# A change to a kernel

A Trainium2 kernel in Tile. Each change is traced through the code before it is run; then its result is given, and at the end why.

## The inputs

From the reference program:

~~~python
kernel_name = 'mk_adaln_d2_jaxref_r8_933be4'
~~~

The reference program's inputs, by name, type and shape:

~~~text
L0_attn_x: float32 [4, 1024, 128]
L0_attn_Wq: float32 [128, 128]
L0_attn_bq: float32 [128]
L0_attn_Wk: float32 [128, 128]
L0_attn_bk: float32 [128]
L0_attn_Wv: float32 [128, 128]
L0_attn_bv: float32 [128]
L0_attn_Wo: float32 [128, 128]
L0_attn_bo: float32 [128]
L0_ffn_gate_w: float32 [16, 128]
L0_ffn_gate_bias: float32 [16]
L0_ffn_w1: float32 [16, 64, 128]
L0_ffn_w2: float32 [16, 128, 64]
L0_ffn_w3: float32 [16, 64, 128]
L0_ffn_ws1: float32 [64, 128]
L0_ffn_ws2: float32 [128, 64]
L0_ffn_ws3: float32 [64, 128]
L0_c: float32 [4, 128]
L0_wmod: float32 [128, 768]
L1_attn_w_qkv: float32 [384, 128]
L1_attn_w_out: float32 [128, 128]
L1_ffn_wqkv: float32 [2, 128, 1536]
L1_ffn_q_scale: float32 [2, 64]
L1_ffn_k_scale: float32 [2, 64]
L1_ffn_wo: float32 [2, 512, 128]
L1_ffn_ln_g: float32 [2, 128]
L1_ffn_ln_b: float32 [2, 128]
L1_ffn_w1: float32 [2, 128, 682]
L1_ffn_b1: float32 [2, 682]
L1_ffn_w2: float32 [2, 341, 128]
L1_ffn_b2: float32 [2, 128]
L1_c: float32 [4, 128]
L1_wmod: float32 [128, 768]
~~~

## The kernel

This version passes the check below. Parts that the changes do not touch are left out, as marked.

~~~python
from contextlib import ExitStack
import numpy as np
import concourse.bass as bass
import concourse.tile as tile
from concourse import mybir
from concourse._compat import with_exitstack
from concourse.masks import make_identity
F32 = mybir.dt.float32
BF16 = mybir.dt.bfloat16
AF = mybir.ActivationFunctionType
ALU = mybir.AluOpType
AX = mybir.AxisListType
PSUM = bass.MemoryType.PSUM
P = 128
B, N, D = 4, 1024, 128
NT = N // P
BLK = 512
NB = N // BLK
NEG = -1.0e30
H0 = 16
E, INTER, TOPK, NG, TOPG = 16, 64, 4, 4, 2
PREFIX = 16
HEADS, DH, DEPTH = 8, 64, 2
HID = 341
CH = (128, 128, 85)
V_BO, V_LG, V_LB, V_B1, V_B2, V_END = 0, 1, 3, 5, 17, 19
C1_END = 1360
R_BQ, R_BV, R_GB, R_QK, R_END = 0, 128, 256, 272, 272 + 2 * 2 * DH
def staggered(units):
    live = []
    for u in units:
        live.append(u)
        live = [x for x in live if next(x, u) is None]
    while live:
        live = [x for x in live if next(x, live) is None]
@with_exitstack
def adaln_blocks(ctx: ExitStack, tc: tile.TileContext, a: dict, out: bass.AP):
    nc = tc.nc
    pe, act, dve, pool = nc.tensor, nc.scalar, nc.vector, nc.gpsimd
    cp = ctx.enter_context(tc.tile_pool(name="const", bufs=1))
    res = ctx.enter_context(tc.tile_pool(name="res", bufs=1))
    def const(name, shape, dtype=F32):
        return cp.tile(shape, dtype, tag=name, name=name)
    def const0(name, shape):
        return c0.tile(shape, F32, tag=name, name=name)
    def bc(ap, shape):
        return ap.unsqueeze(len(ap.shape)).to_broadcast(shape)
    hp = ctx.enter_context(tc.tile_pool(name="hT", bufs=1))
    ctx0 = ctx.enter_context(ExitStack())
    c0 = ctx0.enter_context(tc.tile_pool(name="const0", bufs=1))
    xp = ctx0.enter_context(tc.tile_pool(name="xin", bufs=2))
    xin = []
    def load_x(b):
        t = xp.tile([P, NT, D], F32, tag="xin", name=f"xin{b}")
        nc.sync.dma_start(out=t, in_=a["x"][b * N : (b + 1) * N, :].rearrange("(t p) d -> p t d", p=P))
        xin.append(t)
# ... lines 57 to 71 left out
    hm16, hm4 = hm[:, 0:H0], hm[:, H0 : H0 + 4]
# ... lines 73 to 75 left out
    identb = const("identb", [P, P], BF16)
# ... lines 77 to 83 left out
    xT = [res.tile([P, N], F32, tag=f"xT{b}", name=f"xT{b}") for b in range(B)]
    mods = []
    with tc.tile_pool(name="modps", bufs=2, space=PSUM) as mp:
        sc = const("sc", [P, 2, B])
        act.activation(sc, cT, AF.Silu)
        for blk in range(2):
            ps = mp.tile([P, 6, B], F32, tag="mod", name=f"modps{blk}")
# ... lines 91 to 96 left out
            for j in (2, 5):
                sgn = cp.tile([P, B], F32, tag=f"sgn{blk}{j}", name=f"sgn{blk}{j}")
                dve.tensor_scalar(sgn, m[:, j, :], 0.0, 2.0, ALU.is_ge, ALU.mult)
                mag = cp.tile([P, B], F32, tag=f"mag{blk}{j}", name=f"mag{blk}{j}")
# ... lines 101 to 105 left out
    def layernorm(pp, wp, src, dst, scale, bias, name):
        mean = pp.tile([P, BLK], F32, tag="ln", name=f"mean_{name}")
        pe.matmul(mean, lhsT=avg, rhs=src, start=True, stop=True)
        xc = wp.tile([P, BLK], F32, tag="xc", name=f"xc_{name}")
        dve.tensor_tensor(xc, src, mean, ALU.subtract)
        sq = wp.tile([P, BLK], F32, tag="sq", name=f"sq_{name}")
        act.activation(sq, xc, AF.Square)
        yield
        var = pp.tile([P, BLK], F32, tag="ln", name=f"var_{name}")
        for i in range(4):
            pe.matmul(var[:, i : i + 1], lhsT=sq[:, i * P : (i + 1) * P], rhs=avg[:, 0:1], start=True, stop=True)
        sd = wp.tile([P, 4], F32, tag="sd", name=f"sd_{name}")
        act.activation(sd, var[:, 0:4], AF.Sqrt, bias=eps)
        dve.reciprocal(sd, sd)
        dg = wp.tile([P, 4, P], F32, tag="dg", name=f"dg_{name}")
# ... lines 121 to 123 left out
        rstd = pp.tile([P, BLK], F32, tag="ln", name=f"rstd_{name}")
# ... lines 125 to 127 left out
    def ln_all(src, jscale, jbias, m, pp, wp, name, before=None):
        hs = [hp.tile([P, N], F32, tag=f"hT{b}", name=f"{name}{b}") for b in range(B)]
        def units():
            for b in range(B):
                for k in range(NB):
                    s = slice(k * BLK, (k + 1) * BLK)
                    if before is not None:
                        before(b, k)
                    yield layernorm(
                        pp, wp, src[b][:, s], hs[b][:, s], m[:, jscale, b : b + 1], m[:, jbias, b : b + 1], f"{name}_{b}_{k}"
                    )
        staggered(units())
        return hs
    m = mods[0]
    with tc.tile_pool(name="p0", bufs=4, space=PSUM) as pp, tc.tile_pool(name="w0", bufs=3) as wp:
        def to_features(b, k):
            if k == 0 and b + 2 < B:
                load_x(b + 2)
            tp = pp.tile([P, BLK], F32, tag="tr", name=f"xtr_{b}_{k}")
            for i in range(4):
                pe.transpose(tp[:, i * P : (i + 1) * P], xin[b][:, 4 * k + i, :], ident)
            dve.tensor_copy(xT[b][:, k * BLK : (k + 1) * BLK], tp)
        hT = ln_all(xT, 1, 0, m, pp, wp, "h0", to_features)
# ... lines 151 to 164 left out
    wqkv1 = const("wqkv1", [P, 3, D])
    nc.scalar.dma_start(out=wqkv1, in_=a["wqkv1"])
    wout1 = const("wout1", [P, D])
# ... lines 168 to 183 left out
    with tc.tile_pool(name="mkp", bufs=1) as wp:
        mk32 = wp.tile([P, 2 * P], F32, tag="mk32", name="mk32")
        nc.sync.dma_start(out=mk32, in_=a["masks"])
        dve.tensor_copy(mk.rearrange("p i k -> p (i k)"), mk32)
        c32 = wp.tile([P, C1_END], F32, tag="c32", name="c32")
        nc.sync.dma_start(out=c32, in_=a["cb1"])
        dve.tensor_copy(cb1, c32)
    mks = cb1[:, 0:224].rearrange("p (v k) -> p v k", v=2)
    rk, eh, mt = cb1[:, 224:352], cb1[:, 352:480], cb1[:, 480:576]
    mt0 = cb1[:, 576:960].rearrange("p (c k) -> p c k", c=4)
    eg = cb1[:, 960:1216].rearrange("p (g k) -> p g k", g=2)
    rg, mg = cb1[:, 1216:1344], cb1[:, 1344:1360]
    s_attn = float((8.0**0.5) ** -0.25)
    with (
        tc.tile_pool(name="p1a", bufs=2, space=PSUM) as pqv,
        tc.tile_pool(name="p1b", bufs=2, space=PSUM) as pmid,
        tc.tile_pool(name="p1c", bufs=2, space=PSUM) as pctx,
        tc.tile_pool(name="w1a", bufs=3) as wp,
    ):
        gabo = const("gabo", [P, B])
        dve.tensor_scalar(gabo, m[:, 2, :], cols[:, V_BO : V_BO + 1], None, ALU.mult)
        def linear(b, k, qT, cps):
            nm = f"{b}_{k}"
            ps = pqv.tile([P, 4, 2, D], F32, tag="qv", name=f"qv_{nm}")
# ... lines 208 to 210 left out
            q = wp.tile([P, 4, D], F32, tag="q", name=f"q_{nm}")
            dve.tensor_tensor(q, ps[:, :, 0, :], rows[:, R_BQ : R_BQ + D].unsqueeze(1).to_broadcast([P, 4, D]), ALU.add)
            v = wp.tile([P, 4, D + 1], F32, tag="v", name=f"v_{nm}")
# ... lines 214 to 216 left out
            red = wp.tile([P, 4 * H0], F32, tag="red", name=f"red_{nm}")
# ... lines 218 to 221 left out
            sm = wp.tile([P, 4 * H0], F32, tag="sm", name=f"sm_{nm}")
# ... lines 223 to 225 left out
            ek = wp.tile([P, 4, D], F32, tag="ek", name=f"ek_{nm}")
            act.activation(ek, q, AF.Exp)
            yield
            tp = pmid.tile([P, BLK], F32, tag="mid", name=f"qtr_{nm}")
# ... lines 230 to 236 left out
            rs = wp.tile([P, 1], F32, tag="rs", name=f"rs_{b}")
            dve.reciprocal(rs, cps[:, D : D + 1])
            cx = wp.tile([P, H0, 8], F32, tag="cx", name=f"cx_{b}")
# ... lines 240 to 242 left out
            tp = pmid.tile([P, BLK], F32, tag="mid", name=f"cxtr_{b}")
            pe.transpose(tp[:, 0:P], cx.rearrange("p h e -> p (h e)"), ident)
            cxT = wp.tile([P, D], F32, tag="cxT", name=f"cxT_{b}")
            act.copy(cxT, tp[:, 0:P])
            yield
            mps = pmid.tile([P, BLK], F32, tag="mid", name=f"mps_{b}")
            pe.matmul(mps[:, 0:D], lhsT=cxT, rhs=wo0, start=True, stop=True)
            mo = wp.tile([P, D], F32, tag="mo", name=f"mo_{b}")
            act.copy(mo, mps[:, 0:D])
            yield
            for n in range(NB):
                s = slice(n * BLK, (n + 1) * BLK)
                ops = pmid.tile([P, BLK], F32, tag="mid", name=f"o0_{b}_{n}")
                pe.matmul(ops, lhsT=mo, rhs=qT[:, s], start=True, stop=True)
                og = wp.tile([P, BLK], F32, tag="og", name=f"og_{b}_{n}")
                act.activation(og, ops, AF.Identity, bias=gabo[:, b : b + 1], scale=m[:, 2, b : b + 1])
                pool.tensor_tensor(xT[b][:, s], xT[b][:, s], og, ALU.add)
        def linear_units():
            for b in range(B):
                qT = wp.tile([P, N], F32, tag="qT", name=f"qT0_{b}")
                cps = pctx.tile([P, D + 1], F32, tag="ctx", name=f"ctx_{b}")
                for k in range(NB):
                    yield linear(b, k, qT, cps)
        staggered(linear_units())
    with tc.tile_pool(name="p2", bufs=4, space=PSUM) as pp, tc.tile_pool(name="w2a", bufs=3) as wp:
        hT = ln_all(xT, 4, 3, m, pp, wp, "h1")
    with (
        tc.tile_pool(name="p3", bufs=1, space=PSUM) as pgate,
        tc.tile_pool(name="p4", bufs=2, space=PSUM) as pp,
        tc.tile_pool(name="p4y", bufs=1, space=PSUM) as py,
        tc.tile_pool(name="w3", bufs=2) as wr,
        tc.tile_pool(name="w4", bufs=3) as wp,
    ):
        triE = tri[:, 0 : E * E].unsqueeze(1).to_broadcast([P, NT, E * E])
        triG = tri[:, E * E :].unsqueeze(1).to_broadcast([P, NT, NG * NG])
        def rank(vals, n, tri_b, nm):
            own, other = vals.unsqueeze(3).to_broadcast([P, NT, n, n]), vals.unsqueeze(2).to_broadcast([P, NT, n, n])
            eq = wr.tile([P, NT, n, n], F32, tag=f"eq{n}", name=f"eq{n}_{nm}")
            gt = wr.tile([P, NT, n, n], F32, tag=f"gt{n}", name=f"gt{n}_{nm}")
# ... lines 282 to 287 left out
            r = wr.tile([P, NT, n], F32, tag=f"rank{n}", name=f"rank{n}_{nm}")
# ... lines 289 to 291 left out
        def route(b):
            lg = pgate.tile([P, NT, E], F32, tag="gate", name=f"gate_{b}")
            for t in range(NT):
                pe.matmul(lg[:, t, :], lhsT=hT[b][:, t * P : (t + 1) * P], rhs=wgate, start=True, stop=True)
            so = wr.tile([P, NT, E], F32, tag="so", name=f"so_{b}")
            act.activation(so, lg, AF.Sigmoid)
            sb = wr.tile([P, NT, E], F32, tag="sb", name=f"sb_{b}")
            dve.tensor_tensor(sb, so, rows[:, R_GB : R_GB + E].unsqueeze(1).to_broadcast([P, NT, E]), ALU.add)
            gm = wr.tile([P, NT, NG], F32, tag="gm", name=f"gm_{b}")
# ... lines 301 to 303 left out
            pen = wr.tile([P, NT, NG], F32, tag="pen", name=f"pen_{b}")
# ... lines 305 to 310 left out
            cb = wr.tile([P, NT, E], F32, tag="comb", name=f"comb{b}")
            dve.scalar_tensor_tensor(cb, re, float(TOPK), so, ALU.is_lt, ALU.mult)
            combs[b] = cb
        def experts(b, k, c, y):
# ... lines 315 to 320 left out
            h1 = pp.tile([P, BLK], F32, tag="h1", name=f"h1_{nm}")
            pe.matmul(h1[:r], lhsT=wa, rhs=hT[b][:, s], start=True, stop=True)
            h3 = pp.tile([P, BLK], F32, tag="h3", name=f"h3_{nm}")
            pe.matmul(h3[:r], lhsT=wb, rhs=hT[b][:, s], start=True, stop=True)
            u = wp.tile([P, BLK], F32, tag="u", name=f"u_{nm}")
            act.activation(u[:r], h1[:r], AF.Silu)
            g = wp.tile([P, BLK], F32, tag="g", name=f"g_{nm}")
            dve.tensor_tensor(g[:r], u[:r], h3[:r], ALU.mult)
            if not shared:
                ce = wp.tile([P, 4, 2, INTER], F32, tag="ce", name=f"ce_{nm}")
                w = combs[b][:, 4 * k : 4 * k + 4, 2 * c : 2 * c + 2]
                pool.tensor_copy(ce, bc(w, [P, 4, 2, INTER]))
                cw = pp.tile([P, BLK], F32, tag="cw", name=f"cw_{nm}")
# ... lines 334 to 340 left out
        def expert_units():
            route(0)
            for b in range(B):
                for k in range(NB):
                    if k == NB - 1 and b + 1 < B:
                        route(b + 1)
                    y = py.tile([P, BLK], F32, tag="y", name=f"y_{b}_{k}")
                    for c in range(E // 2 + 1):
                        yield experts(b, k, c, y)
# ... lines 350 to 352 left out
    with tc.tile_pool(name="p5", bufs=4, space=PSUM) as pp, tc.tile_pool(name="w5", bufs=3) as wp:
        hT = ln_all(xT, 1, 0, m, pp, wp, "h2")
    scale1 = float(1.0 / np.sqrt(np.float32(8.0)))
    KB = 32
    W3 = 3 * KB
    NC = N // KB
    with (
        tc.tile_pool(name="p6s", bufs=4, space=PSUM) as pS,
        tc.tile_pool(name="p6t", bufs=2, space=PSUM) as pT,
        tc.tile_pool(name="p6o", bufs=1, space=PSUM) as pO,
        tc.tile_pool(name="p6m", bufs=1, space=PSUM) as pM,
        tc.tile_pool(name="w6b", bufs=2) as wb,
        tc.tile_pool(name="w6", bufs=3) as wp,
    ):
        hm32, hm64 = hx[:, 0:32], hx[:, 32:96]
        def attend1(b):
            q1 = wb.tile([P, N], F32, tag="q", name=f"q1_{b}")
            kt = wb.tile([P, N], F32, tag="k", name=f"k1_{b}", bufs=1)
            kx = wb.tile([P, NC, 4, KB], F32, tag="kx", name=f"kx_{b}")
            kg = wb.tile([P, H0, PREFIX], F32, tag="kg", name=f"kg_{b}")
            nmt = wb.tile([P, N + 2 * KB], BF16, tag="nmt", name=f"nmt_{b}")
            pool.memset(nmt[:, N:], 0.0)
            for k in range(NB):
                s = slice(k * BLK, (k + 1) * BLK)
                qp = pM.tile([P, BLK], F32, tag="mid", name=f"qp_{b}_{k}")
                pe.matmul(qp, lhsT=wqkv1[:, 0, :], rhs=hT[b][:, s], start=True, stop=True)
                act.activation(q1[:, s], qp, AF.Copy, scale=scale1)
                kp = pM.tile([P, BLK], F32, tag="mid", name=f"kp_{b}_{k}")
                pe.matmul(kp, lhsT=wqkv1[:, 1, :], rhs=hT[b][:, s], start=True, stop=True)
                dve.tensor_copy(kt[:, s], kp)
                for i in range(4):
                    c0 = 16 * k + 4 * i
                    pool.tensor_tensor(
                        kx[:, c0 : c0 + 4],
                        kt[:, c0 * KB : (c0 + 4) * KB].rearrange("p (c k) -> p c k", k=KB).unsqueeze(2).to_broadcast([P, 4, 4, KB]),
                        hm4.unsqueeze(1).unsqueeze(3).to_broadcast([P, 4, 4, KB]),
                        ALU.mult,
                    )
                if k == 0:
                    pool.tensor_tensor(
                        kg, kt[:, 0:PREFIX].unsqueeze(1).to_broadcast([P, H0, PREFIX]), bc(hm16, [P, H0, PREFIX]), ALU.mult
                    )
            vp = pM.tile([P, D], F32, tag="mid", name=f"vgp_{b}")
            hr = wb.tile([P, 8, PREFIX], F32, tag="hrg", name=f"hrg_{b}")
            pool.tensor_copy(hr, hT[b][:, 0:PREFIX].unsqueeze(1).to_broadcast([P, 8, PREFIX]))
            pe.matmul(vp, lhsT=hr.rearrange("p h k -> p (h k)"), rhs=wqkv1[:, 2, :], start=True, stop=True)
            vg = wb.tile([P, 2, 64], F32, tag="vg", name=f"vg_{b}")
            dve.tensor_tensor(vg, vp.rearrange("p (g c) -> p g c", g=2), hm64.unsqueeze(1).to_broadcast([P, 2, 64]), ALU.mult)
            vbs, pts, pgs = {}, {}, {}
            HB = 256
            def values(t):
                hr = wp.tile([P, 4, 4, KB], F32, tag="hr", name=f"hr_{b}_{t}")
                pool.tensor_copy(hr, hT[b][:, t * P : (t + 1) * P].rearrange("p (c k) -> p c k", k=KB).unsqueeze(2).to_broadcast([P, 4, 4, KB]))
                vp = pM.tile([P, 4, D], F32, tag="mid", name=f"vp_{b}_{t}")
                for c in range(4):
                    pe.matmul(vp[:, c, :], lhsT=hr[:, c].rearrange("p h k -> p (h k)"), rhs=wqkv1[:, 2, :], start=True, stop=True)
                v = wp.tile([P, 16, 32], F32, tag="vb", name=f"vb_{b}_{t}", bufs=5)
                dve.tensor_tensor(v, vp.rearrange("p c (j e) -> p (c j) e", e=32), hm32.unsqueeze(1).to_broadcast([P, 16, 32]), ALU.mult)
                vbs[t] = v
            def maxima(t):
                nt = f"{b}_{t}"
                S = [pS.tile([P, 4, W3 + PREFIX], F32, tag="s", name=f"s_{nt}_{j}") for j in range(4)]
                for j in range(4):
                    pe.matmul(S[j], lhsT=identb, rhs=mks[:, min(t, 1), :].unsqueeze(1).to_broadcast([P, 4, W3 + PREFIX]), start=True, stop=False)
                for a in range(4):
                    i = 4 * t + a
                    lo = max(0, 2 - i)
                    for j in range(4):
                        rw = slice(32 * j, 32 * j + 32)
                        o = S[j][32 * a : 32 * a + 32, :, lo * KB : W3].rearrange("p h (c k) -> p h c k", k=KB)
                        pe.matmul(
                            o,
                            lhsT=q1[rw, i * KB : (i + 1) * KB],
                            rhs=kx[rw, i - 2 + lo : i + 1].rearrange("p c h k -> p h c k"),
                            start=False,
                            stop=False,
                        )
                for j in range(4):
                    rw = slice(32 * j, 32 * j + 32)
                    pe.matmul(S[j][:, :, W3:], lhsT=q1[rw, t * P : (t + 1) * P], rhs=kg[rw, 4 * j : 4 * j + 4, :], start=False, stop=True)
                mx = wp.tile([P, H0], F32, tag="mx", name=f"mx_{nt}")
                for j in range(4):
                    dve.tensor_reduce(mx[:, 4 * j : 4 * j + 4], S[j], AX.X, ALU.max, negate=True)
                nm = wp.tile([P, 4, 2, H0], BF16, tag="nm", name=f"nm_{nt}")
                mxb = mx.unsqueeze(1).to_broadcast([P, 4, H0])
                dve.tensor_copy(nm[:, :, 0, :], mxb)
                dve.tensor_tensor(nm[:, :, 1, :], mxb, nm[:, :, 0, :], ALU.subtract)
                tp = pM.tile([P, P], BF16, tag="mid", name=f"nmtr_{nt}")
                pe.transpose(tp, nm.rearrange("p r l h -> p (r l h)"), identb)
                act.copy(nmt[:, t * P : (t + 1) * P], tp)
            def weights(t):
                nt = f"{b}_{t}"
                for jp in (0, 2):
                    T = {}
                    for j in (jp, jp + 1):
                        rw = slice(32 * j, 32 * j + 32)
                        T[j] = pT.tile([P, 4, W3], F32, tag="t", name=f"t_{nt}_{j}")
                        if t == 0:
                            m0 = mt0[rw]
                        else:
                            m0 = mt[rw].unsqueeze(1).to_broadcast([32, 4, W3])
                        pe.matmul(T[j], lhsT=rk[rw], rhs=m0, start=True, stop=False)
                    for j in (jp, jp + 1):
                        rw = slice(32 * j, 32 * j + 32)
                        win = nmt[rw, t * P : t * P + W3]
                        win = bass.AP(tensor=win.tensor, offset=win.offset, ap=[win.ap[0], [KB, 4], [1, W3]])
                        pe.matmul(T[j], lhsT=eh[rw], rhs=win, start=False, stop=False)
                    for c in range(4):
                        q0 = (4 * t + c) * KB
                        w = min(W3, N - q0)
                        for j in (jp, jp + 1):
                            rw = slice(32 * j, 32 * j + 32)
                            pe.matmul(T[j][:, c, 0:w], lhsT=kx[rw, 4 * t + c].rearrange("p h k -> p (h k)"), rhs=q1[rw, q0 : q0 + w], start=False, stop=(c == 3))
                    for j in (jp, jp + 1):
                        pt = wp.tile([P, 4, W3], F32, tag="pt", name=f"pt_{nt}_{j}", bufs=20)
                        act.activation(pt, T[j], AF.Exp)
                        pts[t, j] = pt
            def prefix(m):
                s = slice(m * HB, (m + 1) * HB)
                G = pT.tile([P, 2, HB], F32, tag="t", name=f"g_{b}_{m}")
                for g in range(2):
                    pe.matmul(G[:, g, :], lhsT=kg[:, 8 * g : 8 * g + 8, :].rearrange("p h k -> p (h k)"), rhs=q1[:, s], start=True, stop=False)
                    pe.matmul(G[:, g, :], lhsT=eg[0:32, g, :], rhs=nmt[0:32, s], start=False, stop=(m > 0))
                    if m == 0:
                        pe.matmul(G[:, g, 0:PREFIX], lhsT=rg[0:PREFIX], rhs=mg[0:PREFIX], start=False, stop=True)
                pg = wp.tile([P, 2, HB], F32, tag="pg", name=f"pg_{b}_{m}", bufs=2)
                act.activation(pg, G, AF.Exp)
                pgs[m] = pg
            def outputs(m, os):
                O = pO.tile([P, 2, HB], F32, tag="o", name=f"o_{b}_{m}")
                at = (m % 2) * HB
                for x in range(2):
                    for g in range(2):
                        pe.matmul(O[64 * g : 64 * g + 64, x, :], lhsT=hm64 if x else vg[:, g, :], rhs=pgs[m][:, g, :], start=(x == 0), stop=False, skip_group_check=True)
                cs = [c for c in range(8 * m - 2, 8 * m + 8) if c >= 0]
                for c in cs:
                    lo, hi = max(c * KB, m * HB), min(c * KB + W3, (m + 1) * HB)
                    for x in range(2):
                        for j in range(4):
                            pe.matmul(
                                O[32 * j : 32 * j + 32, x, lo - m * HB : hi - m * HB],
                                lhsT=hm32 if x else vbs[c // 4][:, 4 * (c % 4) + j, :],
                                rhs=pts[c // 4, j][:, c % 4, lo - c * KB : hi - c * KB],
                                start=False,
                                stop=(c == cs[-1]),
                                skip_group_check=True,
                            )
                rs = wp.tile([P, HB], F32, tag="rs", name=f"rs_{b}_{m}", bufs=2)
                dve.reciprocal(rs, O[:, 1, :])
                dve.tensor_tensor(os[:, at : at + HB], O[:, 0, :], rs, ALU.mult)
            maxima(0)
            os = None
            for t in range(NT):
                if t + 1 < NT:
                    maxima(t + 1)
                values(t)
                weights(t)
                if t % 2 == 0:
                    continue
                m = t // 2
                if m % 2 == 0:
                    os = wb.tile([P, BLK], F32, tag="os", name=f"os_{b}_{t}")
                prefix(m)
                outputs(m, os)
                if m % 2 == 0:
                    continue
                k = m // 2
                s = slice(k * BLK, (k + 1) * BLK)
                yp = pM.tile([P, BLK], F32, tag="mid", name=f"y1_{b}_{k}")
                pe.matmul(yp, lhsT=wout1, rhs=os, start=True, stop=True)
                dve.scalar_tensor_tensor(xT[b][:, s], yp, mods[1][:, 2, b : b + 1], xT[b][:, s], ALU.mult, ALU.add)
        for b in range(B):
            attend1(b)
    with tc.tile_pool(name="p7", bufs=4, space=PSUM) as pp, tc.tile_pool(name="w7", bufs=3) as wp:
        yT = ln_all(xT, 4, 3, m, pp, wp, "h3")
    def shifted(wp, b, nm):
        h = wp.tile([P, N], F32, tag="hs", name=f"hs_{nm}")
        pool.memset(h[64:128, 0:1], 0.0)
        dve.tensor_copy(h[0:64, :], yT[b][0:64, :])
        dve.tensor_copy(h[64:128, 1:N], yT[b][64:128, 0 : N - 1])
        return h
    for l in range(DEPTH):
        wqkv, wo, w1l, w2l = wl[l]
        with (
            tc.tile_pool(name=f"p8s{l}", bufs=3, space=PSUM) as pscore,
            tc.tile_pool(name=f"p8m{l}", bufs=5, space=PSUM) as pmid,
            tc.tile_pool(name=f"w8t{l}", bufs=1) as wt,
            tc.tile_pool(name=f"w8r{l}", bufs=6) as ring,
            tc.tile_pool(name=f"w8{l}", bufs=2) as wp,
        ):
            ab = wt.tile([P, 2, NT, 2, DH], F32, tag="ab", name=f"ab_{l}")
# ... lines 544 to 555 left out
            def project(b, t, w, hs):
                nt = f"{l}_{b}_{t}_{w}"
                ps = pmid.tile([P, BLK], F32, tag="mid", name=f"qk_{nt}")
                pe.matmul(ps, lhsT=hs[:, t * P : (t + 1) * P], rhs=wqkv[:, w, :], start=True, stop=True)
                ph = ps.rearrange("p (h e) -> p h e", e=DH)
                sq = wp.tile([P, HEADS, DH], F32, tag="sq", name=f"sq_{nt}")
                act.activation(sq, ph, AF.Square)
                rn = wp.tile([P, HEADS], F32, tag="rn", name=f"rn_{nt}", bufs=4)
# ... lines 564 to 567 left out
                qn = wp.tile([P, HEADS, DH], F32, tag="qn", name=f"qn_{nt}", bufs=4)
                dve.tensor_tensor(qn, ph, bc(rn, [P, HEADS, DH]), ALU.mult)
                rb = wp.tile([P, HEADS, DH], F32, tag="rb", name=f"rb_{nt}", bufs=3)
# ... lines 571 to 579 left out
                tp = pmid.tile([P, BLK], F32, tag="mid", name=f"qktr_{nt}")
                for i in range(4):
                    pe.transpose(tp[:, i * P : (i + 1) * P], qf[:, i * P : (i + 1) * P], ident)
                o = ring.tile([P, 4, P], F32, tag=f"qk{w}", name=f"qkT_{nt}")
                act.copy(o.rearrange("p i q -> p (i q)"), tp)
                kept[b, t, w] = o
            def values(b, t, hs):
                nt = f"{l}_{b}_{t}"
                ps = pmid.tile([P, BLK], F32, tag="mid", name=f"v_{nt}")
                pe.matmul(ps, lhsT=hs[:, t * P : (t + 1) * P], rhs=wqkv[:, 2, :], start=True, stop=True)
                v = ring.tile([P, HEADS, DH + 1], F32, tag="v", name=f"vs_{nt}")
                pool.memset(v[:, :, DH : DH + 1], 1.0)
                act.copy(v[:, :, 0:DH], ps.rearrange("p (h e) -> p h e", e=DH))
                ve = ring.tile([P, HEADS, DH + 1], F32, tag="ve", name=f"ve_{nt}")
                pool.tensor_copy(ve[0:64], v[0:64])
                if t == 0:
                    pool.memset(ve[64:128], 0.0)
                else:
                    pool.tensor_copy(ve[64:128], kept[b, t - 1, "v"][64:128])
                kept[b, t, "v"], kept[b, t, "ve"] = v, ve
                yield
            def attend(b, t, j):
# ... lines 602 to 604 left out
                S = pscore.tile([P, 4, P], F32, tag="s", name=f"s_{nt}")
# ... lines 606 to 614 left out
                nmx = wp.tile([P, 4], F32, tag="nmx", name=f"nmx_{nt}", bufs=4)
                dve.tensor_reduce(nmx, S, AX.X, ALU.max)
                dve.tensor_scalar(nmx, nmx, -8.0, None, ALU.mult)
                pr = wp.tile([P, 4, P], F32, tag="pr", name=f"pr_{nt}", bufs=3)
# ... lines 619 to 622 left out
                tp = pmid.tile([P, BLK], F32, tag="mid", name=f"ptr_{nt}")
                for h in range(4):
                    pe.transpose(tp[:, h * P : (h + 1) * P], pr[:, h, :], ident)
                pt = wp.tile([P, 4, P], F32, tag="pt", name=f"pt_{nt}", bufs=3)
# ... lines 627 to 629 left out
                o = pmid.tile([P, BLK], F32, tag="mid", name=f"o_{nt}")
# ... lines 631 to 635 left out
                rs = wp.tile([P, 4, 1], F32, tag="rs", name=f"rs_{nt}", bufs=4)
                dve.reciprocal(rs, o[:, :, DH : DH + 1])
                if j == 0:
                    kept[b, t, "o"] = wp.tile([P, 4, 2, DH], F32, tag="on", name=f"on_{nt}", bufs=3)
# ... lines 640 to 644 left out
                tp = pmid.tile([P, BLK], F32, tag="mid", name=f"otr_{nt}")
# ... lines 646 to 648 left out
                if i == 0:
                    kept[b, "os"] = wp.tile([P, 4, BLK], F32, tag="os", name=f"os_{nt}")
# ... lines 651 to 656 left out
                yp = pmid.tile([P, BLK], F32, tag="mid", name=f"yp_{nt}")
# ... lines 658 to 676 left out
        with (
            tc.tile_pool(name=f"p9l{l}", bufs=2, space=PSUM) as pp,
            tc.tile_pool(name=f"p9{l}", bufs=2, space=PSUM) as pag,
            tc.tile_pool(name=f"w9h{l}", bufs=1) as whn,
            tc.tile_pool(name=f"w9{l}", bufs=3) as wp,
        ):
            hn = [whn.tile([P, N], F32, tag=f"hn{b}", name=f"hn{l}_{b}") for b in range(B)]
            def norm_units():
                for b in range(B):
                    hs = shifted(wp, b, f"m{l}_{b}")
                    for k in range(NB):
                        s = slice(k * BLK, (k + 1) * BLK)
                        lg, lb = cols[:, V_LG + l : V_LG + l + 1], cols[:, V_LB + l : V_LB + l + 1]
                        yield layernorm(pp, wp, hs[:, s], hn[b][:, s], lg, lb, f"m{l}_{b}_{k}")
            def mlp(b, k, j, r, y):
                s = slice(k * BLK, (k + 1) * BLK)
                nm = f"{l}_{b}_{k}_{j}"
                ap = pag.tile([P, BLK], F32, tag="a", name=f"a_{nm}")
                pe.matmul(ap[:r], lhsT=w1l[:, j * P : j * P + r], rhs=hn[b][:, s], start=True, stop=True)
                gp = pag.tile([P, BLK], F32, tag="g", name=f"gm_{nm}")
                pe.matmul(gp[:r], lhsT=w1l[:, HID + j * P : HID + j * P + r], rhs=hn[b][:, s], start=True, stop=True)
                ba, bg = V_B1 + 6 * l + j, V_B1 + 6 * l + 3 + j
                g = wp.tile([P, BLK], F32, tag="ge", name=f"ge_{nm}")
                act.activation(g[:r], gp[:r], AF.Gelu, bias=cols[:r, bg : bg + 1])
                u = wp.tile([P, BLK], F32, tag="um", name=f"um_{nm}")
# ... lines 702 to 706 left out
            def mlp_units():
                for b in range(B):
                    for k in range(NB):
                        y = pag.tile([P, BLK], F32, tag="y", name=f"ym{l}_{b}_{k}")
                        for j, r in enumerate(CH):
                            yield mlp(b, k, j, r, y)
            staggered(norm_units())
            staggered(mlp_units())
    with tc.tile_pool(name="p10", bufs=4, space=PSUM) as pp, tc.tile_pool(name="w10", bufs=3) as wp:
        for b in range(B):
            for k in range(NB):
                s = slice(k * BLK, (k + 1) * BLK)
                dve.scalar_tensor_tensor(xT[b][:, s], yT[b][:, s], m[:, 5, b : b + 1], xT[b][:, s], ALU.mult, ALU.add)
                tp = pp.tile([P, BLK], F32, tag="tr", name=f"otr_{b}_{k}")
                for i in range(4):
                    pe.transpose(tp[:, i * P : (i + 1) * P], xT[b][:, k * BLK + i * P : k * BLK + (i + 1) * P], ident)
                o = wp.tile([P, 4, D], F32, tag="o", name=f"out_{b}_{k}")
# ... lines 724 to 726 left out
def _masks():
    p = np.arange(P)[:, None]
    s = np.arange(P)[None, :]
    even = np.where(s < 64, s, s - 128)
    key = np.where(p < 64, even, s)
    out = []
    for first in (True, False):
        ok = (p >= key) & (p - key <= 64)
        if first:
            ok &= key >= 0
        out.append(np.where(ok, 0.0, NEG))
    return np.concatenate(out, 1).astype(np.float32)
# ... lines 739 to 764 left out
def _own_head():
    p = np.arange(P)[:, None]
    return np.concatenate([p // n == np.arange(w)[None, :] // 8 for n, w in ((32, 32), (16, 64))], 1).astype(np.float32)
def _head_masks():
    p = np.arange(P)[:, None]
    parts = [p // 8 == np.arange(H0)[None, :], (p // 8) % 4 == np.arange(4)[None, :]]
    return np.concatenate(parts, 1).astype(np.float32)
def _tri():
    parts = [(np.arange(n)[None, :] < np.arange(n)[:, None]).reshape(-1) for n in (E, NG)]
    return np.concatenate(parts)[None, :].astype(np.float32)
# ... lines 775 to 783 left out
    scale = base[None, :] ** power[:, None]
    scale = np.concatenate([scale, scale], -1)
# ... lines 786 to 838 left out
def kernel(**inputs):
# ... lines 840 to 843 left out
    aps = {
        k: nc.dram_tensor(f"in_{k}", list(v.shape), mybir.dt.from_np(v.dtype), kind="ExternalInput").ap() for k, v in arrays.items()
    }
    out = nc.dram_tensor("out_0", [B * N, D], F32, kind="ExternalOutput").ap()
# ... lines 848 to 852 left out
~~~

## The check

Each version is built for the chip and then run in the instruction-level simulator with its race detector on. The run must end, and the outputs must be finite and agree with the reference within bounds. A version can fail by a data race, a semaphore race, a deadlock, NaN or inf, wrong values, a read of memory that it has not written, or a refusal by the build. The simulator fills memory that was never written with NaN and refuses most reads of bytes that still belong to an earlier tile. Tile gives a tile its slot at its first write; tiles of one tag take their slots in the order in which the code first writes them, while other ready work may be reordered; a deadlock over slots is found when the kernel is built. The race detector takes semaphore waits and drains, with what follows from them, as order. Queue order serves between TensorE's matmuls and transposes, except in the row-tile case below; on another engine it does not order a compute instruction's write after an earlier compute instruction's read, whatever the distance. It also counts as data races, when nothing orders them, two engines on one PSUM bank and 32-partition quadrant, reads included; two matmuls from different row tiles of one tiling mode into one bank and quadrant; and two Pool instructions in which different Q7 cores both read or both write the same 16 partitions, the cores being counted from each operand's start partition. A wait on an engine's compute instruction covers its earlier compute instructions. Most reads of SBUF or PSUM bytes last written under another tensor's name are refused, padding included.

## Change 1, to the kernel above

~~~diff
--- before.py
+++ after.py
@@ -356,6 +356,7 @@
     KB = 32
     W3 = 3 * KB
     NC = N // KB
+    NG8 = B * NT
     with (
         tc.tile_pool(name="p6s", bufs=4, space=PSUM) as pS,
         tc.tile_pool(name="p6t", bufs=2, space=PSUM) as pT,
@@ -363,166 +364,189 @@
         tc.tile_pool(name="p6m", bufs=1, space=PSUM) as pM,
         tc.tile_pool(name="w6b", bufs=2) as wb,
         tc.tile_pool(name="w6", bufs=3) as wp,
+        tc.manual_schedule(engines={mybir.EngineType.PE}),
     ):
         hm32, hm64 = hx[:, 0:32], hx[:, 32:96]
-        def attend1(b):
-            q1 = wb.tile([P, N], F32, tag="q", name=f"q1_{b}")
-            kt = wb.tile([P, N], F32, tag="k", name=f"k1_{b}", bufs=1)
-            kx = wb.tile([P, NC, 4, KB], F32, tag="kx", name=f"kx_{b}")
-            kg = wb.tile([P, H0, PREFIX], F32, tag="kg", name=f"kg_{b}")
-            nmt = wb.tile([P, N + 2 * KB], BF16, tag="nmt", name=f"nmt_{b}")
-            pool.memset(nmt[:, N:], 0.0)
-            for k in range(NB):
-                s = slice(k * BLK, (k + 1) * BLK)
-                qp = pM.tile([P, BLK], F32, tag="mid", name=f"qp_{b}_{k}")
-                pe.matmul(qp, lhsT=wqkv1[:, 0, :], rhs=hT[b][:, s], start=True, stop=True)
-                act.activation(q1[:, s], qp, AF.Copy, scale=scale1)
-                kp = pM.tile([P, BLK], F32, tag="mid", name=f"kp_{b}_{k}")
-                pe.matmul(kp, lhsT=wqkv1[:, 1, :], rhs=hT[b][:, s], start=True, stop=True)
-                dve.tensor_copy(kt[:, s], kp)
-                for i in range(4):
-                    c0 = 16 * k + 4 * i
-                    pool.tensor_tensor(
-                        kx[:, c0 : c0 + 4],
-                        kt[:, c0 * KB : (c0 + 4) * KB].rearrange("p (c k) -> p c k", k=KB).unsqueeze(2).to_broadcast([P, 4, 4, KB]),
-                        hm4.unsqueeze(1).unsqueeze(3).to_broadcast([P, 4, 4, KB]),
-                        ALU.mult,
-                    )
-                if k == 0:
-                    pool.tensor_tensor(
-                        kg, kt[:, 0:PREFIX].unsqueeze(1).to_broadcast([P, H0, PREFIX]), bc(hm16, [P, H0, PREFIX]), ALU.mult
-                    )
-            vp = pM.tile([P, D], F32, tag="mid", name=f"vgp_{b}")
+        kept = {}
+        def queries(b, k):
+            s = slice(k * BLK, (k + 1) * BLK)
+            if k == 0:
+                kept[b, "q"] = wb.tile([P, N], F32, tag="q", name=f"q1_{b}")
+            qp = pM.tile([P, BLK], F32, tag="mid", name=f"qp_{b}_{k}")
+            pe.matmul(qp, lhsT=wqkv1[:, 0, :], rhs=hT[b][:, s], start=True, stop=True)
+            act.activation(kept[b, "q"][:, s], qp, AF.Copy, scale=scale1)
+        def keys(b, k):
+            s = slice(k * BLK, (k + 1) * BLK)
+            if k == 0:
+                kept[b, "kx"] = wb.tile([P, NC, 4, KB], F32, tag="kx", name=f"kx_{b}")
+                kept[b, "kg"] = wb.tile([P, H0, PREFIX], F32, tag="kg", name=f"kg_{b}")
+                kept[b, "nmt"] = wb.tile([P, N + 2 * KB], BF16, tag="nmt", name=f"nmt_{b}")
+                pool.memset(kept[b, "nmt"][:, N:], 0.0)
+            kx, kg = kept[b, "kx"], kept[b, "kg"]
+            kp = pM.tile([P, BLK], F32, tag="mid", name=f"kp_{b}_{k}")
+            pe.matmul(kp, lhsT=wqkv1[:, 1, :], rhs=hT[b][:, s], start=True, stop=True)
+            kt = wb.tile([P, BLK], F32, tag="k", name=f"k1_{b}_{k}")
+            dve.tensor_copy(kt, kp)
+            if k == 0:
+                pool.tensor_tensor(kg, kt[:, 0:PREFIX].unsqueeze(1).to_broadcast([P, H0, PREFIX]), bc(hm16, [P, H0, PREFIX]), ALU.mult)
+            for i in range(4):
+                c0 = 16 * k + 4 * i
+                pool.tensor_tensor(
+                    kx[:, c0 : c0 + 4],
+                    kt[:, i * P : (i + 1) * P].rearrange("p (c k) -> p c k", k=KB).unsqueeze(2).to_broadcast([P, 4, 4, KB]),
+                    hm4.unsqueeze(1).unsqueeze(3).to_broadcast([P, 4, 4, KB]),
+                    ALU.mult,
+                )
+        def prefix_values(b):
             hr = wb.tile([P, 8, PREFIX], F32, tag="hrg", name=f"hrg_{b}")
             pool.tensor_copy(hr, hT[b][:, 0:PREFIX].unsqueeze(1).to_broadcast([P, 8, PREFIX]))
+            vp = pM.tile([P, D], F32, tag="mid", name=f"vgp_{b}")
             pe.matmul(vp, lhsT=hr.rearrange("p h k -> p (h k)"), rhs=wqkv1[:, 2, :], start=True, stop=True)
             vg = wb.tile([P, 2, 64], F32, tag="vg", name=f"vg_{b}")
             dve.tensor_tensor(vg, vp.rearrange("p (g c) -> p g c", g=2), hm64.unsqueeze(1).to_broadcast([P, 2, 64]), ALU.mult)
-            vbs, pts, pgs = {}, {}, {}
-            HB = 256
-            def values(t):
-                hr = wp.tile([P, 4, 4, KB], F32, tag="hr", name=f"hr_{b}_{t}")
-                pool.tensor_copy(hr, hT[b][:, t * P : (t + 1) * P].rearrange("p (c k) -> p c k", k=KB).unsqueeze(2).to_broadcast([P, 4, 4, KB]))
-                vp = pM.tile([P, 4, D], F32, tag="mid", name=f"vp_{b}_{t}")
-                for c in range(4):
-                    pe.matmul(vp[:, c, :], lhsT=hr[:, c].rearrange("p h k -> p (h k)"), rhs=wqkv1[:, 2, :], start=True, stop=True)
-                v = wp.tile([P, 16, 32], F32, tag="vb", name=f"vb_{b}_{t}", bufs=5)
-                dve.tensor_tensor(v, vp.rearrange("p c (j e) -> p (c j) e", e=32), hm32.unsqueeze(1).to_broadcast([P, 16, 32]), ALU.mult)
-                vbs[t] = v
-            def maxima(t):
-                nt = f"{b}_{t}"
-                S = [pS.tile([P, 4, W3 + PREFIX], F32, tag="s", name=f"s_{nt}_{j}") for j in range(4)]
-                for j in range(4):
-                    pe.matmul(S[j], lhsT=identb, rhs=mks[:, min(t, 1), :].unsqueeze(1).to_broadcast([P, 4, W3 + PREFIX]), start=True, stop=False)
-                for a in range(4):
-                    i = 4 * t + a
-                    lo = max(0, 2 - i)
-                    for j in range(4):
-                        rw = slice(32 * j, 32 * j + 32)
-                        o = S[j][32 * a : 32 * a + 32, :, lo * KB : W3].rearrange("p h (c k) -> p h c k", k=KB)
-                        pe.matmul(
-                            o,
-                            lhsT=q1[rw, i * KB : (i + 1) * KB],
-                            rhs=kx[rw, i - 2 + lo : i + 1].rearrange("p c h k -> p h c k"),
-                            start=False,
-                            stop=False,
-                        )
+            kept[b, "vg"] = vg
+        def values(b, t):
+            hr = wp.tile([P, 4, 4, KB], F32, tag="hr", name=f"hr_{b}_{t}")
+            pool.tensor_copy(hr, hT[b][:, t * P : (t + 1) * P].rearrange("p (c k) -> p c k", k=KB).unsqueeze(2).to_broadcast([P, 4, 4, KB]))
+            vp = pM.tile([P, 4, D], F32, tag="mid", name=f"vp_{b}_{t}")
+            for c in range(4):
+                pe.matmul(vp[:, c, :], lhsT=hr[:, c].rearrange("p h k -> p (h k)"), rhs=wqkv1[:, 2, :], start=True, stop=True)
+            v = wp.tile([P, 16, 32], F32, tag="vb", name=f"vb_{b}_{t}", bufs=4)
+            dve.tensor_tensor(v, vp.rearrange("p c (j e) -> p (c j) e", e=32), hm32.unsqueeze(1).to_broadcast([P, 16, 32]), ALU.mult)
+            kept[b, t, "v"] = v
+        def scores(b, t):
+            nt = f"{b}_{t}"
+            q1, kx, kg = kept[b, "q"], kept[b, "kx"], kept[b, "kg"]
+            S = [pS.tile([P, 512], F32, tag="s", name=f"s_{nt}_{j}") for j in range(4)]
+            sv = [x[:, 0 : 4 * (W3 + PREFIX)].rearrange("p (h k) -> p h k", h=4) for x in S]
+            for j in range(4):
+                pe.matmul(sv[j], lhsT=identb, rhs=mks[:, min(t, 1), :].unsqueeze(1).to_broadcast([P, 4, W3 + PREFIX]), start=True, stop=False)
+            for a in range(4):
+                i = 4 * t + a
+                lo = max(0, 2 - i)
                 for j in range(4):
                     rw = slice(32 * j, 32 * j + 32)
-                    pe.matmul(S[j][:, :, W3:], lhsT=q1[rw, t * P : (t + 1) * P], rhs=kg[rw, 4 * j : 4 * j + 4, :], start=False, stop=True)
-                mx = wp.tile([P, H0], F32, tag="mx", name=f"mx_{nt}")
-                for j in range(4):
-                    dve.tensor_reduce(mx[:, 4 * j : 4 * j + 4], S[j], AX.X, ALU.max, negate=True)
-                nm = wp.tile([P, 4, 2, H0], BF16, tag="nm", name=f"nm_{nt}")
-                mxb = mx.unsqueeze(1).to_broadcast([P, 4, H0])
-                dve.tensor_copy(nm[:, :, 0, :], mxb)
-                dve.tensor_tensor(nm[:, :, 1, :], mxb, nm[:, :, 0, :], ALU.subtract)
-                tp = pM.tile([P, P], BF16, tag="mid", name=f"nmtr_{nt}")
-                pe.transpose(tp, nm.rearrange("p r l h -> p (r l h)"), identb)
-                act.copy(nmt[:, t * P : (t + 1) * P], tp)
-            def weights(t):
-                nt = f"{b}_{t}"
-                for jp in (0, 2):
-                    T = {}
-                    for j in (jp, jp + 1):
-                        rw = slice(32 * j, 32 * j + 32)
-                        T[j] = pT.tile([P, 4, W3], F32, tag="t", name=f"t_{nt}_{j}")
-                        if t == 0:
-                            m0 = mt0[rw]
-                        else:
-                            m0 = mt[rw].unsqueeze(1).to_broadcast([32, 4, W3])
-                        pe.matmul(T[j], lhsT=rk[rw], rhs=m0, start=True, stop=False)
-                    for j in (jp, jp + 1):
-                        rw = slice(32 * j, 32 * j + 32)
-                        win = nmt[rw, t * P : t * P + W3]
-                        win = bass.AP(tensor=win.tensor, offset=win.offset, ap=[win.ap[0], [KB, 4], [1, W3]])
-                        pe.matmul(T[j], lhsT=eh[rw], rhs=win, start=False, stop=False)
-                    for c in range(4):
-                        q0 = (4 * t + c) * KB
-                        w = min(W3, N - q0)
-                        for j in (jp, jp + 1):
-                            rw = slice(32 * j, 32 * j + 32)
-                            pe.matmul(T[j][:, c, 0:w], lhsT=kx[rw, 4 * t + c].rearrange("p h k -> p (h k)"), rhs=q1[rw, q0 : q0 + w], start=False, stop=(c == 3))
-                    for j in (jp, jp + 1):
-                        pt = wp.tile([P, 4, W3], F32, tag="pt", name=f"pt_{nt}_{j}", bufs=20)
-                        act.activation(pt, T[j], AF.Exp)
-                        pts[t, j] = pt
-            def prefix(m):
-                s = slice(m * HB, (m + 1) * HB)
-                G = pT.tile([P, 2, HB], F32, tag="t", name=f"g_{b}_{m}")
+                    pe.matmul(
+                        sv[j][32 * a : 32 * a + 32, :, lo * KB : W3].rearrange("p h (c k) -> p h c k", k=KB),
+                        lhsT=q1[rw, i * KB : (i + 1) * KB],
+                        rhs=kx[rw, i - 2 + lo : i + 1].rearrange("p c h k -> p h c k"),
+                        start=False,
+                        stop=False,
+                    )
+            for j in range(4):
+                rw = slice(32 * j, 32 * j + 32)
+                pe.matmul(sv[j][:, :, W3:], lhsT=q1[rw, t * P : (t + 1) * P], rhs=kg[rw, 4 * j : 4 * j + 4, :], start=False, stop=True)
+            mx = wp.tile([P, H0], F32, tag="mx", name=f"mx_{nt}")
+            for j in range(4):
+                dve.tensor_reduce(mx[:, 4 * j : 4 * j + 4], sv[j], AX.X, ALU.max, negate=True)
+            nm = wp.tile([P, 4, 2, H0], BF16, tag="nm", name=f"nm_{nt}")
+            mxb = mx.unsqueeze(1).to_broadcast([P, 4, H0])
+            dve.tensor_copy(nm[:, :, 0, :], mxb)
+            dve.tensor_tensor(nm[:, :, 1, :], mxb, nm[:, :, 0, :], ALU.subtract)
+            kept[b, t, "nm"] = nm, S[3]
+        def maxima(b, t):
+            nm, S = kept[b, t, "nm"]
+            tp = S[:, 448:512].bitcast(BF16)
+            pe.transpose(tp, nm.rearrange("p r l h -> p (r l h)"), identb)
+            act.copy(kept[b, "nmt"][:, t * P : (t + 1) * P], tp)
+        def weights(b, t, js):
+            nt = f"{b}_{t}"
+            q1, kx, nmt = kept[b, "q"], kept[b, "kx"], kept[b, "nmt"]
+            T = {}
+            for j in js:
+                rw = slice(32 * j, 32 * j + 32)
+                T[j] = pT.tile([P, 4, W3], F32, tag="t", name=f"t_{nt}_{j}")
+                m0 = mt0[rw] if t == 0 else mt[rw].unsqueeze(1).to_broadcast([32, 4, W3])
+                pe.matmul(T[j], lhsT=rk[rw], rhs=m0, start=True, stop=False)
+            for j in js:
+                rw = slice(32 * j, 32 * j + 32)
+                win = nmt[rw, t * P : t * P + W3]
+                win = bass.AP(tensor=win.tensor, offset=win.offset, ap=[win.ap[0], [KB, 4], [1, W3]])
+                pe.matmul(T[j], lhsT=eh[rw], rhs=win, start=False, stop=False)
+            for c in range(4):
+                q0 = (4 * t + c) * KB
+                w = min(W3, N - q0)
+                for j in js:
+                    rw = slice(32 * j, 32 * j + 32)
+                    pe.matmul(T[j][:, c, 0:w], lhsT=kx[rw, 4 * t + c].rearrange("p h k -> p (h k)"), rhs=q1[rw, q0 : q0 + w], start=False, stop=(c == 3))
+            for j in js:
+                pt = wp.tile([P, 4, W3], F32, tag="pt", name=f"pt_{nt}_{j}", bufs=14)
+                act.activation(pt, T[j], AF.Exp)
+                kept[b, t, "p", j] = pt
+        def prefix(b, t):
+            s = slice(t * P, (t + 1) * P)
+            q1, kg, nmt = kept[b, "q"], kept[b, "kg"], kept[b, "nmt"]
+            G = kept.pop("go", None)
+            if G is None:
+                G = pO.tile([P, 4, P], F32, tag="o", name=f"o_{b}_{t}_x")
+            G = G[:, 2:4, :]
+            for g in range(2):
+                pe.matmul(G[:, g, :], lhsT=kg[:, 8 * g : 8 * g + 8, :].rearrange("p h k -> p (h k)"), rhs=q1[:, s], start=True, stop=False)
+                pe.matmul(G[:, g, :], lhsT=eg[0:32, g, :], rhs=nmt[0:32, s], start=False, stop=(t > 0))
+                if t == 0:
+                    pe.matmul(G[:, g, 0:PREFIX], lhsT=rg[0:PREFIX], rhs=mg[0:PREFIX], start=False, stop=True)
+            pg = wp.tile([P, 2, P], F32, tag="pg", name=f"pg_{b}_{t}")
+            act.activation(pg, G, AF.Exp)
+            kept[b, t, "pg"] = pg
+        def outputs(b, t):
+            O = pO.tile([P, 4, P], F32, tag="o", name=f"o_{b}_{t}")
+            kept["go"] = O
+            for x in range(2):
                 for g in range(2):
-                    pe.matmul(G[:, g, :], lhsT=kg[:, 8 * g : 8 * g + 8, :].rearrange("p h k -> p (h k)"), rhs=q1[:, s], start=True, stop=False)
-                    pe.matmul(G[:, g, :], lhsT=eg[0:32, g, :], rhs=nmt[0:32, s], start=False, stop=(m > 0))
-                    if m == 0:
-                        pe.matmul(G[:, g, 0:PREFIX], lhsT=rg[0:PREFIX], rhs=mg[0:PREFIX], start=False, stop=True)
-                pg = wp.tile([P, 2, HB], F32, tag="pg", name=f"pg_{b}_{m}", bufs=2)
-                act.activation(pg, G, AF.Exp)
-                pgs[m] = pg
-            def outputs(m, os):
-                O = pO.tile([P, 2, HB], F32, tag="o", name=f"o_{b}_{m}")
-                at = (m % 2) * HB
+                    pe.matmul(
+                        O[64 * g : 64 * g + 64, x, :], lhsT=hm64 if x else kept[b, "vg"][:, g, :], rhs=kept[b, t, "pg"][:, g, :],
+                        start=(x == 0), stop=False, skip_group_check=True,
+                    )
+            cs = [c for c in range(4 * t - 2, 4 * t + 4) if c >= 0]
+            for c in cs:
+                lo, hi = max(c * KB, t * P), min(c * KB + W3, (t + 1) * P)
                 for x in range(2):
-                    for g in range(2):
-                        pe.matmul(O[64 * g : 64 * g + 64, x, :], lhsT=hm64 if x else vg[:, g, :], rhs=pgs[m][:, g, :], start=(x == 0), stop=False, skip_group_check=True)
-                cs = [c for c in range(8 * m - 2, 8 * m + 8) if c >= 0]
-                for c in cs:
-                    lo, hi = max(c * KB, m * HB), min(c * KB + W3, (m + 1) * HB)
-                    for x in range(2):
-                        for j in range(4):
-                            pe.matmul(
-                                O[32 * j : 32 * j + 32, x, lo - m * HB : hi - m * HB],
-                                lhsT=hm32 if x else vbs[c // 4][:, 4 * (c % 4) + j, :],
-                                rhs=pts[c // 4, j][:, c % 4, lo - c * KB : hi - c * KB],
-                                start=False,
-                                stop=(c == cs[-1]),
-                                skip_group_check=True,
-                            )
-                rs = wp.tile([P, HB], F32, tag="rs", name=f"rs_{b}_{m}", bufs=2)
-                dve.reciprocal(rs, O[:, 1, :])
-                dve.tensor_tensor(os[:, at : at + HB], O[:, 0, :], rs, ALU.mult)
-            maxima(0)
-            os = None
-            for t in range(NT):
-                if t + 1 < NT:
-                    maxima(t + 1)
-                values(t)
-                weights(t)
-                if t % 2 == 0:
-                    continue
-                m = t // 2
-                if m % 2 == 0:
-                    os = wb.tile([P, BLK], F32, tag="os", name=f"os_{b}_{t}")
-                prefix(m)
-                outputs(m, os)
-                if m % 2 == 0:
-                    continue
-                k = m // 2
-                s = slice(k * BLK, (k + 1) * BLK)
-                yp = pM.tile([P, BLK], F32, tag="mid", name=f"y1_{b}_{k}")
-                pe.matmul(yp, lhsT=wout1, rhs=os, start=True, stop=True)
-                dve.scalar_tensor_tensor(xT[b][:, s], yp, mods[1][:, 2, b : b + 1], xT[b][:, s], ALU.mult, ALU.add)
-        for b in range(B):
-            attend1(b)
+                    for j in range(4):
+                        pe.matmul(
+                            O[32 * j : 32 * j + 32, x, lo - t * P : hi - t * P],
+                            lhsT=hm32 if x else kept[b, c // 4, "v"][:, 4 * (c % 4) + j, :],
+                            rhs=kept[b, c // 4, "p", j][:, c % 4, lo - c * KB : hi - c * KB],
+                            start=False, stop=(c == cs[-1]), skip_group_check=True,
+                        )
+            if t % 4 == 0:
+                kept[b, t // 4, "os"] = wb.tile([P, BLK], F32, tag="os", name=f"os_{b}_{t}")
+            os = kept[b, t // 4, "os"]
+            rs = wp.tile([P, P], F32, tag="rs", name=f"rs_{b}_{t}")
+            dve.reciprocal(rs, O[:, 1, :])
+            dve.tensor_tensor(os[:, (t % 4) * P : (t % 4 + 1) * P], O[:, 0, :], rs, ALU.mult)
+        def project_out(b, k):
+            s = slice(k * BLK, (k + 1) * BLK)
+            yp = pM.tile([P, BLK], F32, tag="mid", name=f"y1_{b}_{k}")
+            pe.matmul(yp, lhsT=wout1, rhs=kept[b, k, "os"], start=True, stop=True)
+            dve.scalar_tensor_tensor(xT[b][:, s], yp, mods[1][:, 2, b : b + 1], xT[b][:, s], ALU.mult, ALU.add)
+        def when(g, f, *args):
+            if 0 <= g < NG8:
+                f(*divmod(g, NT), *args)
+        for k in range(NB):
+            queries(0, k)
+            keys(0, k)
+        prefix_values(0)
+        scores(0, 0)
+        maxima(0, 0)
+        scores(0, 1)
+        for g in range(NG8 + 2):
+            b, t = divmod(g, NT)
+            ahead = b + 1 < B
+            when(g + 1, maxima)
+            when(g + 2, scores)
+            if ahead and t in (2, 4):
+                queries(b + 1, t // 2 - 1)
+            when(g, weights, (0, 1))
+            when(g - 1, outputs)
+            if ahead and t == 1:
+                prefix_values(b + 1)
+            when(g, weights, (2, 3))
+            when(g, values)
+            when(g, prefix)
+            if g % 4 == 1 and g > 4:
+                project_out((g - 5) // NT, (g - 5) % NT // 4)
+            if ahead and t in (3, 5):
+                keys(b + 1, t // 2 - 1)
     with tc.tile_pool(name="p7", bufs=4, space=PSUM) as pp, tc.tile_pool(name="w7", bufs=3) as wp:
         yT = ln_all(xT, 4, 3, m, pp, wp, "h3")
     def shifted(wp, b, nm):
~~~

### Trace

1. Hunks in order.
- Hunk 1 adds `NG8 = B * NT` = 32.
- Hunk 2 enters `tc.manual_schedule(engines={mybir.EngineType.PE})` last in the `with`. It replaces `attend1` by stage functions sharing a dict `kept`.
- `kt` becomes [P, BLK] with 2 slots (was [P, N] with 1).
- `vb` goes from 5 to 4 slots and `pt` from 20 to 14. `pg` becomes 3 of [P,2,128] and `rs` 3 of [P,128].
- `S` becomes [P, 512], and the bf16 transpose moves from tag `mid` into columns 448:512 of `S[3]`.
- `O` becomes [P,4,P], with halves 0:2 for outputs and 2:4 for the prefix scores `G`. `G` thus leaves tag `t` for tag `o`.
- The batch loop becomes a pipeline over g = 0..33.

2. PSUM size. `pS` takes 4 banks, `pT` 2, `pO` 1 and `pM` 1, total 8. `S` is 512 fp32 = 2048 bytes, exactly one bank; `O` is 4*128 fp32, also one bank. The Trainium skill's PSUM page gives 8 banks of 2 KiB. This fits.

3. SBUF. `kt` is 4096 bytes before and after. `vb` loses 2048 bytes, `pt` loses 6*1536, and `pg` goes from 4096 to 3072. `rs` goes from 2048 to 1536. The total shrinks.

4. Trips of the pipeline. The prologue runs `queries`/`keys` for b=0, then `prefix_values(0)`, scores 0, maxima 0, scores 1.
- g=0: maxima 1, scores 2, weights 0 (0,1), weights 0 (2,3), values 0, and prefix 0 with a fresh `o` tile.
- g=1: maxima 2, scores 3, weights 1 in halves around outputs 0, `prefix_values(1)`, values 1, prefix 1.
- g=6: `scores(1,0)` needs q, kx, kg of batch 1. Queries came at t=2,4 and keys at t=3,5, so all are written.
- g=31: maxima 32 and scores 33 are skipped by `0 <= g < NG8`.
- g=32: outputs 31. g=33: only `project_out`.

5. Does `weights(t)` read nmt before it is written? The window covers t*128 to t*128+192. The first 128 columns come from maxima t and the next 64 from maxima t+1, which `when(g + 1, maxima)` issues earlier in the same trip. For t=7 the end is 1088 = N + 64, covered by `pool.memset(kept[b, "nmt"][:, N:], 0.0)`. Every byte has a writer under its own name.

6. Slots under fixed PE order: can PE reach a write whose slot is freed only by later PE work?
- Tag `s`: four tiles per scores call, four slots. `S[3]` of step t stays live until the copy in `maxima(t)`. Order is maxima(g+1) then scores(g+2), and in the prologue maxima 0 then scores 1. The old four are released by earlier PE work.
- Tag `t`: two tiles, their Exps, then two more; nothing else uses it.
- Tag `mid`: each tile is written by PE and read once by ACT or DVE before the next is needed. No two are open together.
- Tag `o`: `outputs(g)` needs the tile of `outputs(g-1)`, last touched by the Exp of `prefix(g)`, issued in the prior trip.

7. SBUF slots in the same test. For `pt`, before outputs(g-1) the live tiles are 4 of g-2, 4 of g-1 and 2 of g: 10 of 14. After it, 4 of g-1 plus 4 of g make 8. `vb`: outputs(g-1) reads v of g-2 and g-1, and values(g) comes after, so at most 3 of 4. `pg`: prefix g follows outputs(g-1), so one is pending of 3. `os`: the one for t=4 is first written at g=5 before `project_out(0,0)`, which uses 2 slots; the third comes at g=9, after the first was read. No cycle over these.

8. Per-batch buffers with two slots. `q`(2) is first written at g=10; the last reader of `q`(0) is prefix 7 at g=7. `kx`, `kg` and `nmt` of batch 2 come at g=11. `vg`(2) comes at g=9, after outputs 7 at g=8. `kt` is freed by Pool multiplies into `kx`, whose slot is already free by then.

9. Written bits in the shared `o` bank. In `outputs`, x=0 with start clears quadrants 0-1 and then 2-3. The x=1 matmuls have no start, find clear bits and overwrite. The rest accumulate on set bits. Then `prefix` issues start=True on `G[:, 0, :]`, clearing bits for the whole bank. The PSUM page says bits are cleared, not data, and O's sums are already complete. Within G, group 0 finishes before group 1's start. No later matmul adds to O, so the values survive.

10. Collision in that bank. DVE reads `O[:, 1, :]` and `O[:, 0, :]` while PE next writes columns 2:4 of the same bank; the bytes are disjoint. It is one tile, and Tile serialises same-bank pairs of two engines within a tensor, so PE waits for the DVE reads. ACT's Exp reads after PE, and the next O waits for the release of the tile.

11. The transpose into `S[3]`. 64 fp32 columns become 128 bf16, matching `tp` [P,128] and the bf16 input. It starts on a 4-byte boundary with an even, unit-step run, so the page's pairing rule lands each element at its own address. It clears the bank's bits, but `sv[3]` finished: `nm` depends on all four reductions. So DVE has finished reading before PE writes, and the ACT copy follows. bf16 reads of PSUM by ScalarE are legal.

12. Row tiles. `S[j]`'s 32-row matmuls all use rows 32j; `T[j]` uses rows 32j only; G's small ones use rows 0:32 and 0:16, both row tile 0. The rest are full height. Within one tile, no two row tiles of one mode meet in a bank and quadrant.

13. Indices in `outputs`. For t=3, cs = 10..15. c=10 covers 320..416, clipped to 384..416, pt columns 64:96. c=15 is 480..512, columns 0:32. c=9 ends at 384 and is rightly absent. `vb` and `pt` are read for t=2 and 3, both written. The prefix mask `rg`/`mg` is applied at t=0 on 16 columns, as before at m=0.

14. `project_out`: g=5 gives (0,0) after outputs 0..3; g=9 gives (0,1) after 4..7; g=33 gives (3,1). All eight blocks are done once.

15. Scope. The outer `m` is not rebound, and `a` is local in `scores`. The loops assign only `b`, `t`, `k`, `g` and `ahead`. The later `kept` in the local layers has its setup in left-out lines. The closures here have already run by then.

16. Pool instructions all start at partition 0, so the core split stays the same. DVE's two-input operations also start at partition 0.

17. Weighing. No fault was found. The riskiest new access is `G` in the bank of `O`; it is closed by O being complete before `prefix` and by the same-tile bank ordering. The next is the bitcast region of `S[3]`, closed by the dependence through `nm` and by maxima preceding the next scores. Some doubt stays on how the builder takes `manual_schedule`. The forecast is a pass.

Verdict before the run: it passes the check (chance of passing: 83 in 100).

### Result

The version passed the check. It also gave the right result on a Trainium2 chip.

## Why change 1 passed

A near version read memory that it had not written, or went out of bounds:

~~~text
RuntimeError: Attempt to read data for sbuf tensor os_0_4_3483 (id: 562) accessed memory that's potentially conflicting with
  - gt16_e2_1576 (line 281, id: 309)
~~~

From that version to this one:

~~~diff
--- before.py
+++ after.py
@@ -510,6 +510,6 @@
                         )
             if t % 4 == 0:
-                kept[b, "os"] = wb.tile([P, BLK], F32, tag="os", name=f"os_{b}_{t}")
-            os = kept[b, "os"]
+                kept[b, t // 4, "os"] = wb.tile([P, BLK], F32, tag="os", name=f"os_{b}_{t}")
+            os = kept[b, t // 4, "os"]
             rs = wp.tile([P, P], F32, tag="rs", name=f"rs_{b}_{t}")
             dve.reciprocal(rs, O[:, 1, :])
@@ -518,5 +518,5 @@
             s = slice(k * BLK, (k + 1) * BLK)
             yp = pM.tile([P, BLK], F32, tag="mid", name=f"y1_{b}_{k}")
-            pe.matmul(yp, lhsT=wout1, rhs=kept[b, "os"], start=True, stop=True)
+            pe.matmul(yp, lhsT=wout1, rhs=kept[b, k, "os"], start=True, stop=True)
             dve.scalar_tensor_tensor(xT[b][:, s], yp, mods[1][:, 2, b : b + 1], xT[b][:, s], ALU.mult, ALU.add)
         def when(g, f, *args):
~~~

The easiest place to break is the hand-over of `os` from `outputs` to `project_out`. `project_out` runs one trip late. At g=5 `when(g - 1, outputs)` is `outputs(0, 4)`, which makes the tile `os_0_4`, and only afterwards does `project_out(0, 0)` run. At g=9 `outputs(1, 0)` comes before `project_out(0, 1)`, but under another `b`.

This version keeps the tile as `kept[b, t // 4, "os"]`, and the projection reads `kept[b, k, "os"]`. So at g=5 it gets `os_0_0`, filled in all 512 columns by t=0..3. Two `os` slots hold both tiles. The third tile is first written at g=9, after PE read the first at g=5.

The near version had one key, `kept[b, "os"]`. At g=5 it already named `os_0_4`, of which only columns 0:128 were written. The matmul with all 512 columns as `rhs` read the other 384, still bytes of `gt16_e2_1576`. The message names that tensor pair. That the reader is this matmul is likely, since the differing lines leave no other. The deciding rule is the check's refusal to read bytes last written under another tensor's name.

The shared PSUM banks hold for separate reasons: `nm` depends on all four reductions before the transpose enters `S[3]`, and O's sums are complete before `prefix` clears written bits, which by the PSUM page leaves data intact.

The trace in hindsight. Steps 7 and 14 come nearest to the deciding place. Step 7 saw that the t=4 tile "is first written at g=5 before `project_out(0,0)`" and counted the two slots. Step 14 has the projection trips right. Neither quotes `kept[b, k, "os"]`, the key that makes the late projection pick the older tile, and step 17 ranks `G` and `S[3]` as riskiest instead. The main risk was therefore only half closed. Steps 9 to 11 close the PSUM sharing soundly. 

The result settles the doubt about `manual_schedule` in step 17, and the separate chip run agrees. Step 15 mentions left-out lines of the local layers, but nothing rested on them.

To carry over. When a pipelined rewrite passes tiles through a dictionary and the consumer runs a stage late, check at each block border which tile its key names at the consumer's trip, beside the slot count.
